# A change to a kernel

A Trainium2 kernel in raw Bass. Each change is traced through the code before it is run; then its result is given, and at the end why.

## The inputs

The reference program's inputs, by name, type and shape:

~~~text
x: float32 [6250, 128]
src: int32 [106250]
dst: int32 [106250]
edge_attr_32: float32 [106250, 32]
edge_weight: float32 [106250]
L0_gnn_w1: float32 [128, 128]
L0_gnn_b1: float32 [128]
L0_gnn_w2: float32 [128, 128]
L0_gnn_b2: float32 [128]
L1_gnn_weight: float32 [128, 128]
L1_gnn_att: float32 [1, 4, 64]
L1_gnn_bias: float32 [128]
L2_gnn_W1_w: float32 [128, 128]
L2_gnn_W1_b: float32 [128]
L3_gnn_Wq: float32 [128, 128]
L3_gnn_bq: float32 [128]
L3_gnn_Wk: float32 [128, 128]
L3_gnn_bk: float32 [128]
L3_gnn_Wv: float32 [128, 128]
L3_gnn_bv: float32 [128]
L3_gnn_We: float32 [32, 128]
L3_gnn_Wskip: float32 [128, 128]
L3_gnn_bskip: float32 [128]
~~~

## The kernel

This version passes the check below. Parts that the changes do not touch are left out, as marked.

~~~python
from contextlib import ExitStack
import numpy as np
import concourse.bass as bass
import concourse.mybir as mybir
F32 = mybir.dt.float32
BF16 = mybir.dt.bfloat16
I32 = mybir.dt.int32
ALU = mybir.AluOpType
ACT = mybir.ActivationFunctionType
AX_X = mybir.AxisListType.X
P = 128
N_NODES = 6250
N_EDGES = 106250
D = 128
HEADS = 4
HC = D // HEADS
EDGE_DIM = 32
CHUNK = P
GROUP = 8
CHUNKS = -(-N_EDGES // (CHUNK * GROUP)) * GROUP
GROUPS = CHUNKS // GROUP
E_PAD = CHUNKS * CHUNK
RING = 4
ROUNDS = GROUPS // RING
HALF = GROUP // 2
TILES = 52
N_PAD = TILES * P
# ... lines 28 to 31 left out
SUPERS = 8
ROWS = CHUNKS // SUPERS
SUPER_GROUPS = ROWS // GROUP
# ... lines 35 to 40 left out
    def sb(self, ctx, name, shape, dt=F32):
        return ctx.enter_context(self.nc.sbuf_tensor(name, shape, dt))
    def ps(self, ctx, name, shape):
        return ctx.enter_context(self.nc.psum_tensor(name, shape, F32))
    def sem(self, name):
        return self.nc.alloc_semaphore(name)
def wide(ap, n):
    return ap.unsqueeze(2).to_broadcast([ap.shape[0], ap.shape[1], n])
def along(ap, k):
    return ap.unsqueeze(1).to_broadcast([ap.shape[0], k, ap.shape[1]])
def load_bases(eng, regs, base_row, first):
    eng.load(regs, base_row[0:1, bass.ds(first, GROUP)])
    return [eng.snap(r, min_val=0, max_val=N_NODES) for r in regs]
class Kept:
    def __init__(self, core, ctx):
        def sb(name, shape, dt=F32):
            return core.sb(ctx, name, shape, dt)
        self.ident = sb("ident", [P, P])
        self.iota = sb("iota", [P, P])
        self.iota_p = sb("iota_p", [P, 1])
        self.src = sb("src_index", [P, CHUNKS + RING * GROUP], I32)
        self.local = sb("local_dst", [P, CHUNKS + HALF])
        self.base_row = sb("base_row", [1, CHUNKS], I32)
# ... lines 64 to 76 left out
        self.local_rows = dram("local_rows", P, CHUNKS, BF16)
# ... lines 78 to 95 left out
def set_up(core, k, x, src_cols, dst_cols, base_row):
    nc = core.nc
    with ExitStack() as ctx:
        def sb(name, shape, dt=F32):
            return core.sb(ctx, name, shape, dt)
# ... lines 101 to 115 left out
        seen = sb("seen", [P, TILES])
# ... lines 117 to 124 left out
        step = core.sem("setup_vector_step")
# ... lines 126 to 135 left out
        half = CHUNKS // 2
# ... lines 137 to 148 left out
        def _(pool):
# ... lines 150 to 155 left out
            nc.gpsimd.affine_select(out=k.ident[:], in_=k.ident[:], compare_op=ALU.not_equal, fill=1.0,
                                    base=0, pattern=[[-1, P]], channel_multiplier=1).then_inc(made, 1)
# ... lines 158 to 223 left out
def sum_over_edges(core, k, name, table, width, acc, kinds):
    nc = core.nc
    with ExitStack() as ctx:
        rows = core.sb(ctx, f"{name}_rows", [P, RING, GROUP, width])
        index = core.sb(ctx, f"{name}_index", [P, RING, GROUP], I32)
        hot = core.sb(ctx, f"{name}_hot", [P, 2, HALF, P])
        sums = [core.ps(ctx, f"{name}_sums{h}", [P, kinds, HALF, P]) for h in range(2)]
# ... lines 231 to 233 left out
        hot_ready = core.sem(f"{name}_hot_ready")
        summed = core.sem(f"{name}_summed")
        added = core.sem(f"{name}_added")
        FREE, EMPTY = 2 * RING, 2 * HALF
# ... lines 238 to 257 left out
        def _(pe):
            pe.sem_inc(summed, FREE)
            with pe.Fori(0, ROUNDS) as i:
                for r in range(RING):
                    pe.wait_ge(landing[r], i * 16 * GROUP + 16 * GROUP)
                    for h in range(2):
                        pe.wait_ge(hot_ready, i * 2 * RING + (2 * r + h + 1))
                        pe.wait_ge(added, i * 2 * RING * HALF + ((2 * r + h) * HALF + HALF))
                        for c in range(HALF):
                            row = rows[:, r, HALF * h + c, :]
# ... lines 268 to 275 left out
        def _(dve):
            base = [dve.alloc_register(f"{name}_base{c}") for c in range(GROUP)]
            def make_hot(first, h):
                nc.vector.tensor_tensor(hot[:, h, :, :], wide(k.local[:, bass.ds(first, HALF)], P),
                                        along(k.iota[:], HALF), ALU.is_equal).then_inc(hot_ready, 1)
            nc.vector.memset(acc, 0.0).then_inc(added, EMPTY)
            make_hot(0, 0)
            with dve.Fori(0, ROUNDS) as i:
                for r in range(RING):
                    first_node = load_bases(dve, base, k.base_row, i * RING * GROUP + r * GROUP)
                    for h in range(2):
# ... lines 287 to 290 left out
                        for c in range(HALF):
                            dve.wait_ge(added, i * 2 * RING * HALF + (EMPTY + n * HALF + c))
                            at = first_node[HALF * h + c]
                            window = acc[:, :, bass.ds(at, P)]
# ... lines 295 to 299 left out
        self.sem, self.steps = core.sem(name), steps
# ... lines 301 to 308 left out
def propagate_nodes(core, k, acc, table):
    nc = core.nc
    with ExitStack() as ctx:
        features = core.sb(ctx, "hop_features", [P, QUAD * P])
        weighted = core.sb(ctx, "hop_weighted", [P, QUAD, D])
# ... lines 314 to 338 left out
        def _(dve):
# ... lines 340 to 345 left out
            with dve.Fori(0, QUADS) as i:
# ... lines 347 to 353 left out
                nc.vector.tensor_tensor(scaled, scaled, weighted[:], ALU.add).then_inc(mixed.sem, 1)
                mixed.wait(dve, i, 3)
        @block.sync
        def _(sp):
            with sp.Fori(0, QUADS) as i:
                mixed.wait(sp, i, 3)
                sp.dma_start(rows_of(table, i), k.scaled[:, bass.ds(i * QUAD, QUAD), :]).then_inc(stored, 16)
            sp.wait_ge(stored, 16 * QUADS)
class Norm:
# ... lines 363 to 370 left out
    def vector(self, dve, i, vector, v, scalar, s):
# ... lines 372 to 377 left out
        dve.sem_inc(self.held, 1)
# ... lines 379 to 388 left out
    def scalar(self, act, i, vector, v, scalar):
        vector.wait(act, i, v + 2)
        self.nc.scalar.activation(self.deviation[:], self.mean_var[:, :, 1], ACT.Sqrt,
                                  bias=self.eps[:]).then_inc(scalar.sem, 1)
def leave_l0(core, k, ins, acc, x_out, table, dst_table):
    nc = core.nc
    WT = D + 2 * HEADS
    with ExitStack() as ctx:
        def sb(name, shape, dt=F32):
            return core.sb(ctx, f"l0_{name}", shape, dt)
# ... lines 399 to 427 left out
        def _(sp):
# ... lines 429 to 433 left out
            sp.dma_start(att[:].rearrange("p h s c -> p (h s c)"),
                         ins["L1_gnn_att"].rearrange("a h c -> a (h c)").to_broadcast([P, 2 * D])).then_inc(loaded, 16)
            stored.start(sp)
            with sp.Fori(0, QUADS) as i:
# ... lines 438 to 441 left out
                sp.dma_start(rows_of(dst_table, i), h[:, :, D + HEADS:WT]).then_inc(stored.sem, 16)
            stored.wait_before(sp, QUADS, 48)
        @block.vector
        def _(dve):
# ... lines 446 to 448 left out
            nc.vector.tensor_scalar(half_dinv[:], k.dinv[:], 0.5, None, ALU.mult).then_inc(ready, 1)
            dve.wait_ge(loaded, 96)
            heads = w_heads[:, 0:D].rearrange("p (h c) -> p h c", h=HEADS)
            for s in range(2):
                nc.vector.tensor_tensor(product[:], heads, att[:, :, s, :], ALU.mult).then_inc(ready, 1)
                dve.wait_ge(ready, 4 + 2 * s)
                nc.vector.tensor_reduce(w_heads[:, D + HEADS * s:D + HEADS * (s + 1)], product[:], AX_X,
                                        ALU.add).then_inc(ready, 1)
# ... lines 457 to 459 left out
            nc.vector.tensor_tensor(b12[:], w_ps[0:1, D:2 * D], b2[:], ALU.add).then_inc(ready, 1)
# ... lines 461 to 463 left out
            with dve.Fori(0, QUADS) as i:
                tiles = bass.ds(i * QUAD, QUAD)
                T.wait(dve, i, 1)
                nc.vector.tensor_tensor(mix[:], nodes[:], k.scaled[:, tiles, :], ALU.add).then_inc(V.sem, 1)
                V.wait(dve, i, 1)
                nc.vector.tensor_tensor(mix[:], mix[:], wide(half_dinv[:, tiles], D), ALU.mult).then_inc(V.sem, 1)
                V.wait(dve, i, 2)
                nc.vector.scalar_tensor_tensor(out=mix[:], in0=k.x[:, tiles, :], scalar=0.5, in1=mix[:],
                                               op0=ALU.mult, op1=ALU.add).then_inc(V.sem, 1)
                T.wait(dve, i, 3)
                stored.wait_before(dve, i, 48)
                nc.vector.tensor_tensor(z[:], out_ps[:], k.x[:, tiles, :], ALU.add).then_inc(V.sem, 1)
# ... lines 476 to 508 left out
        def _(act):
            A.start(act)
            act.wait_ge(ready, READY)
            with act.Fori(0, QUADS) as i:
                T.wait_before(act, i, 1)
                nc.scalar.copy(features[:], acc[:, 0, bass.ds(i * (QUAD * P), QUAD * P)]).then_inc(A.sem, 1)
                T.wait(act, i, 2)
                nc.scalar.activation(relu_t[:].rearrange("p (t n) -> p t n", t=QUAD), turned_ps[:],
                                     ACT.Relu).then_inc(A.sem, 1)
# ... lines 518 to 524 left out
def mark_segments(core, k, dst_line):
    nc = core.nc
    with ExitStack() as ctx:
        def sb(name, shape, dt=F32):
            return core.sb(ctx, f"mark_{name}", shape, dt)
        names = [sb(n, [ROWS, SUPERS, P], I32) for n in ("before", "here", "after")]
        values = [sb(n, [ROWS, SUPERS, P]) for n in ("before_f", "here_f", "after_f")]
        local = sb("local", [ROWS, SUPERS, P], BF16)
        row_keeps = sb("row_keeps", [ROWS, 2, SUPERS])
        level_ps = core.ps(ctx, "mark_level", [HEADS, 2, SUPERS, P])
        loaded, step, turned, stored = (core.sem(f"mark_{n}") for n in ("loaded", "step", "turned", "stored"))
# ... lines 536 to 538 left out
        def _(sp):
            for n in range(3):
                sp.dma_start(names[n][:], dst_line[n:n + E_PAD].rearrange("(s p e) -> p s e", s=SUPERS, p=ROWS)
                             ).then_inc(loaded, 16)
            sp.wait_ge(step, 4)
            sp.dma_start(k.local_rows.rearrange("(s p) e -> p s e", p=ROWS), local[:]).then_inc(stored, 16)
            sp.wait_ge(stored, 16)
        @block.vector
        def _(dve):
            dve.wait_ge(loaded, 48)
            for n in range(3):
                nc.vector.tensor_copy(values[n][:], names[n][:]).then_inc(step, 1)
            dve.wait_ge(step, 3)
            before, here, after = (v[:] for v in values)
            first = values[1][:, :, 0:1].to_broadcast([ROWS, SUPERS, P])
            nc.vector.tensor_tensor(local[:], here, first, ALU.subtract).then_inc(step, 1)
            nc.vector.tensor_tensor(k.goes_on[:], here, before, ALU.is_equal).then_inc(step, 1)
            nc.vector.tensor_tensor(k.stays[:], here, after, ALU.is_equal).then_inc(step, 1)
            nc.vector.tensor_tensor(k.ends[:], here, after, ALU.not_equal).then_inc(step, 1)
            dve.wait_ge(step, 7)
            nc.vector.tensor_scalar(k.reset[:], k.goes_on[:], -1.0, BIG, ALU.add, ALU.mult).then_inc(step, 1)
            nc.vector.tensor_reduce(row_keeps[:, 0, :], k.goes_on[:], AX_X, ALU.min).then_inc(step, 1)
            nc.vector.tensor_reduce(row_keeps[:, 1, :], k.stays[:], AX_X, ALU.min).then_inc(step, 1)
            nc.vector.memset(k.heads_on[:], 1.0).then_inc(step, 1)
            dve.wait_ge(turned, 1)
            nc.vector.tensor_copy(k.row_goes_on[:], level_ps[:, 0, :, 0:ROWS]).then_inc(step, 1)
            nc.vector.tensor_copy(k.row_stays[:], level_ps[:, 1, :, 0:ROWS]).then_inc(step, 1)
            dve.wait_ge(step, 13)
            nc.vector.tensor_scalar(k.row_reset[:], k.row_goes_on[:], -1.0, BIG, ALU.add, ALU.mult
                                    ).then_inc(step, 1)
        @block.gpsimd
        def _(pool):
            pool.wait_ge(step, 11)
            nc.gpsimd.affine_select(out=k.heads_on[:], in_=k.heads_on[:], compare_op=ALU.is_ge, fill=0.0,
                                    base=0, pattern=[[1, D]], channel_multiplier=-HC).then_inc(heads_cut, 1)
            pool.wait_ge(heads_cut, 1)
            nc.gpsimd.affine_select(out=k.heads_on[:], in_=k.heads_on[:], compare_op=ALU.is_ge, fill=0.0,
                                    base=HC - 1, pattern=[[-1, D]], channel_multiplier=HC).then_inc(heads_cut, 1)
        @block.tensor
        def _(pe):
            pe.wait_ge(step, 10)
            for kind in range(2):
                for s in range(SUPERS):
                    keeps = row_keeps[:, kind, s:s + 1].to_broadcast([ROWS, HEADS])
                    mm = nc.tensor.transpose(level_ps[:, kind, s, 0:ROWS], keeps, k.ident[0:ROWS, 0:ROWS])
            mm.then_inc(turned, 1)
class SegmentSoftmax:
# ... lines 586 to 588 left out
    def __init__(self, core, k, ctx, name, scale):
        def sb(n, shape, dt=F32):
            return core.sb(ctx, f"{name}_{n}", shape, dt)
        self.nc, self.k, self.scale = core.nc, k, scale
        self.logits = sb("logits", [P, ROWS, HEADS])
# ... lines 594 to 626 left out
    def vector(self, dve, s):
        nc, k, V, T, A = self.nc, self.k, self.V, self.T, self.A
        reset, goes_on, ends, row_reset, row_goes_on = (
            m[:, bass.ds(s, 1), :].rearrange("p a e -> p (a e)")
            for m in (k.reset, k.goes_on, k.ends, k.row_reset, k.row_goes_on))
        def scans(out, keep, x, initial, op0, op1, back=False):
            for h in range(HEADS):
# ... lines 634 to 636 left out
                first = initial if isinstance(initial, float) else initial[:, h:h + 1]
                last = nc.vector.tensor_tensor_scan(out=o, data0=a, data1=b, initial=first, op0=op0, op1=op1)
            last.then_inc(V.sem, 1)
        def both_ways(x, level, level_back, keep, row_keep, empty, op0, op1, v, t):
# ... lines 641 to 650 left out
            nc.vector.tensor_tensor(self.at_end[:], self.run[:], along(ends, HEADS), ALU.mult).then_inc(V.sem, 1)
            V.wait(dve, s, v + 5)
            scans(self.whole, stays, self.at_end, 0.0, ALU.mult, ALU.add, back=True)
# ... lines 654 to 656 left out
            nc.vector.tensor_tensor_scan(out=level_back[:, 0:ROWS][:, ::-1], data0=row_stays[:, ::-1],
                                         data1=self.level_ps[:, ::-1], initial=level_back[:, ROWS:],
                                         op0=ALU.mult, op1=ALU.add).then_inc(V.sem, 1)
# ... lines 660 to 662 left out
            scans(self.whole, stays, self.at_end, self.carried, ALU.mult, ALU.add, back=True)
        nc.vector.tensor_copy(self.stays[:], k.stays[:, bass.ds(s, 1), :].rearrange("p a e -> p (a e)")
                              ).then_inc(self.copied, 1)
        nc.vector.tensor_copy(self.row_stays[:], k.row_stays[:, bass.ds(s, 1), :].rearrange("p a e -> p (a e)")
# ... lines 667 to 671 left out
        both_ways(self.lg, self.row_max, self.row_max_back, reset, row_reset, -BIG, ALU.add, ALU.max, 1, 1)
# ... lines 673 to 678 left out
        nc.vector.tensor_tensor(self.row_sum[:, 0:1], self.row_sum[:, ROWS:], self.factor[:],
                                ALU.mult).then_inc(V.sem, 1)
        both_ways(self.lg, self.row_sum, self.row_sum_back, goes_on, row_goes_on, 0.0, ALU.mult, ALU.add, 15, 5)
# ... lines 682 to 689 left out
        nc.vector.tensor_tensor(self.lg[:], self.lg[:], self.whole[:], ALU.mult).then_inc(V.sem, 1)
        nc.vector.tensor_tensor(self.factor[:], self.factor[:], self.row_sum[:, 0:1], ALU.mult
# ... lines 692 to 696 left out
    def tensor(self, pe, s):
        nc, k, V, T, A = self.nc, self.k, self.V, self.T, self.A
        V.wait_before(pe, s, self.VECTOR_STEPS)
        for h in range(HEADS):
            mm = nc.tensor.transpose(self.rows_ps[:, h, :], self.logits[:, :, h], k.ident[:])
        mm.then_inc(T.sem, 1)
        def both_ways(level, level_back, v):
# ... lines 704 to 706 left out
            pe.sem_inc(self.held, 1)
# ... lines 708 to 711 left out
            pe.sem_inc(self.held, 1)
            nc.tensor.transpose(self.back_ps, level_back[:, 1:ROWS + 1], k.ident[0:HEADS, 0:HEADS]
                                ).then_inc(T.sem, 1)
        both_ways(self.row_max, self.row_max_back, 1)
        both_ways(self.row_sum, self.row_sum_back, 15)
        V.wait(pe, s, 31)
        nc.tensor.matmul(self.rescale_ps, k.heads_on[:], self.factor[:], start=True, stop=True)
        for h in range(HEADS):
            mm = nc.tensor.transpose(self.weights_ps[:, h, :], self.lg[:, h, :], k.ident[0:ROWS, 0:ROWS])
        mm.then_inc(T.sem, 1)
    def scalar(self, act, s):
        nc, V, T, A = self.nc, self.V, self.T, self.A
        T.wait(act, s, 1)
        nc.scalar.activation(self.lg[:], self.rows_ps, ACT.Copy, scale=self.scale).then_inc(A.sem, 1)
        V.wait(act, s, 13)
        nc.scalar.activation(self.factor[:], self.shift[:], ACT.Exp).then_inc(A.sem, 1)
        V.wait(act, s, 14)
        nc.scalar.activation(self.lg[:], self.lg[:], ACT.Exp).then_inc(A.sem, 1)
def attend(core, k, name, table, width, dst_table, dst_width, acc, scale, edge_attr_t=None, w_edge=None):
    nc = core.nc
    edges = edge_attr_t is not None
    LOOK = 4 if edges else 2
    with ExitStack() as ctx:
        def sb(n, shape, dt=F32):
            return core.sb(ctx, f"{name}_{n}", shape, dt)
        softmax = SegmentSoftmax(core, k, ctx, name, scale)
# ... lines 738 to 752 stand in the diff
        edge_ps = [core.ps(ctx, f"{name}_edge{h}", [P, HALF, D]) for h in range(2)] if edges else None
        staged = core.sem(f"{name}_staged")
# ... lines 755 to 775 stand in the diff
                superchunk(s, True, True)
            superchunk(SUPERS, False, True)
        @block.gpsimd
        def _(pool):
            def gather(i):
                for r in range(RING):
                    pool.wait_ge(staged, i * RING + (r + 1))
                    pool.sem_inc(taken, 1)
                    for c in range(GROUP):
                        nc.gpsimd.indirect_dma_start(
                            out=rows[:, r, c, :], out_offset=None, in_=table,
                            in_offset=bass.IndirectOffsetOnAxis(ap=index[:, r * GROUP + c:r * GROUP + c + 1],
                                                                axis=0)).then_inc(landing[r], 16)
                    if r > 0:
                        pool.wait_ge(landing[r - 1], i * 16 * GROUP + 16 * GROUP)
                        pool.sem_inc(landed, 1)
                    elif not isinstance(i, int):
                        pool.wait_ge(landing[RING - 1], i * 16 * GROUP)
                        pool.sem_inc(landed, 1)
            gather(0)
            with pool.Fori(1, ROUNDS) as i:
                gather(i)
            pool.wait_ge(landing[RING - 1], ROUNDS * 16 * GROUP)
            pool.sem_inc(landed, 1)
        @block.sync
        def _(sp):
# ... lines 802 to 820 stand in the diff
            def stage(group, slot):
                nc.scalar.copy(index[:, bass.ds(slot * GROUP, GROUP)], k.src[:, bass.ds(group * GROUP, GROUP)]
# ... lines 823 to 890 stand in the diff
            over_supers(pe, superchunk)
# ... lines 892 to 957 stand in the diff
                    node = dve.snap(base[0], min_val=0, max_val=N_NODES)
                    if summing:
                        dve.wait_ge(added, s * ROWS + EMPTY)
                    else:
                        dve.wait_ge(added, EMPTY)
                    column = acc[:, 0, bass.ds(node, 1)]
                    nc.vector.tensor_scalar(column, column, softmax.rescale[:], None, ALU.mult
                                            ).then_inc(rescaled, 1)
                    dve.wait_ge(rescaled, s + 1)
            over_supers(dve, superchunk)
            dve.wait_ge(added, EMPTY + CHUNKS)
def leave_l1(core, k, ins, acc, x_in, x_out, table):
    nc = core.nc
    with ExitStack() as ctx:
        def sb(name, shape, dt=F32):
            return core.sb(ctx, f"l1n_{name}", shape, dt)
        bias = sb("bias", [P, D])
        features = sb("features", [P, QUAD * P])
        x = sb("x", [P, QUAD, D])
        z = sb("z", [P, QUAD, D])
        weighted = sb("weighted", [P, QUAD, D + 1])
        norm = Norm(core, ctx, "l1n", z)
        nodes = core.ps(ctx, "l1n_nodes", [P, QUAD, D])
# ... lines 981 to 989 left out
        def _(sp):
            sp.dma_start(bias[:], ins["L1_gnn_bias"].rearrange("(a f) -> a f", a=1).to_broadcast([P, D])
# ... lines 992 to 994 left out
            def store(i):
                V.wait(sp, i, 8)
                sp.dma_start(rows_of(x_out, i), z[:]).then_inc(stored.sem, 16)
                sp.dma_start(rows_of(table, i), weighted[:]).then_inc(stored.sem, 16)
            with sp.Fori(1, QUADS) as i:
# ... lines 1000 to 1005 left out
        def _(dve):
# ... lines 1007 to 1009 left out
            with dve.Fori(0, QUADS) as i:
                inverse = wide(k.deg_inv[:, bass.ds(i * QUAD, QUAD)], D)
# ... lines 1012 to 1014 left out
                nc.vector.tensor_tensor(z[:], nodes[:], x[:], ALU.add).then_inc(V.sem, 1)
                V.wait(dve, i, 1)
                nc.vector.tensor_tensor(z[:], z[:], along(bias[:], QUAD), ALU.add).then_inc(V.sem, 1)
                norm.vector(dve, i, V, 2, A, 2)
                V.wait(dve, i, 6)
                nc.vector.tensor_tensor(weighted[:, :, 0:D], z[:], inverse, ALU.mult).then_inc(V.sem, 1)
                nc.vector.tensor_copy(weighted[:, :, D:D + 1], wide(k.deg_inv[:, bass.ds(i * QUAD, QUAD)], 1)
                                      ).then_inc(V.sem, 1)
        @block.tensor
        def _(pe):
            T.start(pe)
            with pe.Fori(0, QUADS) as i:
# ... lines 1027 to 1032 left out
        def _(act):
            A.start(act)
            act.wait_ge(ready, 1)
            with act.Fori(0, QUADS) as i:
                T.wait_before(act, i, 1)
                nc.scalar.copy(features[:], acc[:, 0, bass.ds(i * (QUAD * P), QUAD * P)]).then_inc(A.sem, 1)
                norm.scalar(act, i, V, 2, A)
def leave_l2(core, k, ins, acc, x_in, table, dst_table, x_skip):
    nc = core.nc
    with ExitStack() as ctx:
        def sb(name, shape, dt=F32):
            return core.sb(ctx, f"l2_{name}", shape, dt)
        w3t = sb("w3t", [P, D])
        bias = sb("bias", [P, D])
# ... lines 1047 to 1073 left out
        def _(sp):
            sp.dma_start(w3t[:], ins["w3_t"]).then_inc(loaded, 16)
            sp.dma_start(bias[:], ins["L2_gnn_W1_b"].rearrange("(a f) -> a f", a=1).to_broadcast([P, D])
# ... lines 1077 to 1083 left out
            def store(i):
# ... lines 1085 to 1088 left out
                sp.dma_start(rows_of(dst_table, i), heads[:, :, 2 * D:3 * D]).then_inc(stored.sem, 16)
                sp.dma_start(rows_of(x_skip[:, D:2 * D], i), heads[:, :, 3 * D:]).then_inc(stored.sem, 16)
            with sp.Fori(1, QUADS) as i:
# ... lines 1092 to 1097 left out
        def _(dve):
# ... lines 1099 to 1102 left out
            with dve.Fori(0, QUADS) as i:
                T.wait(dve, i, 1)
                dve.wait_ge(x_loaded, i * 16 + 16)
                nc.vector.tensor_tensor(cross[:], nodes[:], x[:], ALU.mult).then_inc(V.sem, 1)
                nc.vector.tensor_copy(n_sum[:], n_ps[:, 0:QUAD]).then_inc(V.sem, 1)
                stored.wait_before(dve, i, 64)
                nc.vector.tensor_tensor(z[:], x[:], along(bias[:], QUAD), ALU.add).then_inc(V.sem, 1)
                V.wait(dve, i, 3)
                nc.vector.tensor_tensor(z[:], z[:], wide(n_sum[:], D), ALU.mult).then_inc(V.sem, 1)
                V.wait(dve, i, 4)
                T.wait(dve, i, 3)
                nc.vector.tensor_tensor(z[:], z[:], out_ps[:], ALU.add).then_inc(V.sem, 1)
                V.wait(dve, i, 5)
                nc.vector.tensor_tensor(z[:], z[:], wide(k.deg_inv[:, bass.ds(i * QUAD, QUAD)], D), ALU.mult
                                        ).then_inc(V.sem, 1)
                V.wait(dve, i, 6)
                nc.vector.scalar_tensor_tensor(out=z[:], in0=z[:], scalar=0.01, in1=z[:], op0=ALU.mult,
                                               op1=ALU.max).then_inc(V.sem, 1)
                V.wait(dve, i, 7)
                nc.vector.tensor_tensor(z[:], z[:], x[:], ALU.add).then_inc(V.sem, 1)
                norm.vector(dve, i, V, 8, A, 4)
        @block.tensor
        def _(pe):
# ... lines 1126 to 1128 left out
            with pe.Fori(0, QUADS) as i:
# ... lines 1130 to 1155 left out
        def _(act):
            A.start(act)
            act.wait_ge(ready, 1)
            with act.Fori(0, QUADS) as i:
                T.wait_before(act, i, 1)
                nc.scalar.copy(features[:], acc[:, 0, bass.ds(i * (QUAD * P), QUAD * P)]).then_inc(A.sem, 1)
                nc.scalar.copy(counts[:], acc[0:1, 1, bass.ds(i * (QUAD * P), QUAD * P)]).then_inc(A.sem, 1)
# ... lines 1163 to 1170 left out
def leave_l3(core, k, acc, x_skip, out):
    nc = core.nc
    with ExitStack() as ctx:
        def sb(name, shape, dt=F32):
            return core.sb(ctx, f"l3n_{name}", shape, dt)
# ... lines 1176 to 1200 left out
        def _(dve):
            V.start(dve)
            nc.vector.memset(norm.eps[:], EPS).then_inc(ready, 1)
            with dve.Fori(0, QUADS) as i:
# ... lines 1205 to 1207 left out
                nc.vector.tensor_tensor(z[:], nodes[:], x[:, :, D:2 * D], ALU.add).then_inc(V.sem, 1)
                V.wait(dve, i, 1)
                nc.vector.scalar_tensor_tensor(out=z[:], in0=z[:], scalar=0.0, in1=x[:, :, 0:D], op0=ALU.max,
                                               op1=ALU.add).then_inc(V.sem, 1)
# ... lines 1212 to 1222 left out
        def _(act):
            A.start(act)
            act.wait_ge(ready, 1)
            with act.Fori(0, QUADS) as i:
                T.wait_before(act, i, 1)
                nc.scalar.copy(features[:], acc[:, 0, bass.ds(i * (QUAD * P), QUAD * P)]).then_inc(A.sem, 1)
                norm.scalar(act, i, V, 2, A)
def build(nc, ins, out):
    core = Core(nc)
    with ExitStack() as ctx:
        k = Kept(core, ctx)
        with ExitStack() as l0:
            k.x = core.sb(l0, "x_nodes", [P, TILES, D])
            k.scaled = core.sb(l0, "x_scaled", [P, TILES, D])
            acc = core.sb(l0, "l0_acc", [P, 1, N_PAD])
# ... lines 1238 to 1244 left out
        with ExitStack() as l1:
            acc = core.sb(l1, "l1_acc", [P, 1, N_PAD])
            attend(core, k, "l1", k.table1, D + HEADS, k.dst1, HEADS, acc[:], 1.0)
            leave_l1(core, k, ins, acc, k.x1, k.x2, k.table2)
        with ExitStack() as l2:
            acc = core.sb(l2, "l2_acc", [P, 2, N_PAD])
            sum_over_edges(core, k, "l2", k.table2, D + 1, acc[:], 2)
            leave_l2(core, k, ins, acc, k.x2, k.table3, k.dst3, k.x_skip)
        with ExitStack() as l3:
            acc = core.sb(l3, "l3_acc", [P, 1, N_PAD])
# ... lines 1255 to 1283 left out
~~~

## The check

Each version is built for the chip and then run in the instruction-level simulator with its race detector on. The run must end, and the outputs must be finite and agree with the reference within bounds. A version can fail by a data race, a semaphore race, a deadlock, NaN or inf, wrong values, a read of memory that it has not written, or a refusal by the build. The simulator fills memory that was never written with NaN and refuses most reads of bytes that still belong to an earlier tile. The race detector takes semaphore waits and drains, with what follows from them, as order. Queue order serves between TensorE's matmuls and transposes, except in the row-tile case below; on another engine it does not order a compute instruction's write after an earlier compute instruction's read, whatever the distance. It also counts as data races, when nothing orders them, two engines on one PSUM bank and 32-partition quadrant, reads included; two matmuls from different row tiles of one tiling mode into one bank and quadrant; and two Pool instructions in which different Q7 cores both read or both write the same 16 partitions, the cores being counted from each operand's start partition. A wait on an engine's compute instruction covers its earlier compute instructions. Most reads of SBUF or PSUM bytes last written under another tensor's name are refused, padding included.

## Change 1, to the kernel above

~~~diff
--- before.py
+++ after.py
@@ -738,15 +738,14 @@
         rows = sb("rows", [P, RING, GROUP, width])
         kept = sb("kept", [P, ROWS, D])
         index = sb("index", [P, RING * GROUP], I32)
-        target = sb("target", [P, 2 * HALF, dst_width])
-        local_all = sb("local_all", [P, 2, HALF * P], BF16)
-        distance = sb("distance", [P, 2, HALF * P])
-        pick = sb("pick", [P, 2, HALF, P])
+        target = sb("target", [P, 2, 2, HALF, dst_width])
+        local_all = sb("local_all", [P, 2, 2, HALF * P], BF16)
+        distance = sb("distance", [P, HALF * P])
+        pick = sb("pick", [P, 2, 2, HALF, P])
         hot = sb("hot", [P, 2, HALF, P])
         message = sb("message", [P, 2, HALF, D])
-        minus_p = sb("minus_p", [P, 1])
         key = sb("key", [P, 2, HALF, D if edges else HEADS])
-        attr = sb("attr", [EDGE_DIM, 2, HALF * P]) if edges else None
+        attr = sb("attr", [EDGE_DIM, 2, 2, HALF * P]) if edges else None
         we = sb("we", [EDGE_DIM, D]) if edges else None
         sums = [core.ps(ctx, f"{name}_sums{h}", [P, 1, HALF, P]) for h in range(2)]
         seen = [core.ps(ctx, f"{name}_seen{h}", [P, HALF, D]) for h in range(2)]
@@ -755,21 +754,31 @@
         taken = core.sem(f"{name}_taken")
         landing = [core.sem(f"{name}_landing{r}") for r in range(RING)]
         landed = core.sem(f"{name}_landed")
-        windows = [core.sem(f"{name}_windows{h}") for h in range(2)]
-        constant = core.sem(f"{name}_constant")
+        windows = [[core.sem(f"{name}_windows{w}{h}") for h in range(2)] for w in range(2)]
         we_loaded = core.sem(f"{name}_we_loaded")
         distance_ready = core.sem(f"{name}_distance")
         picked = core.sem(f"{name}_pick")
         values_kept = core.sem(f"{name}_values_kept")
         looked = core.sem(f"{name}_looked")
         logit = core.sem(f"{name}_logit_steps")
-        prepared = core.sem(f"{name}_prepared")
+        weighted = core.sem(f"{name}_weighted")
+        spread = core.sem(f"{name}_hot_distance")
+        hot_ready = core.sem(f"{name}_hot_ready")
         summed = core.sem(f"{name}_summed")
         added = core.sem(f"{name}_added")
         rescaled = core.sem(f"{name}_rescaled")
         EMPTY = 2 * HALF
         DMAS = HALF + (2 if edges else 1)
+        PAIRS = (SUPER_GROUPS - 1) // 2
         block = ctx.enter_context(nc.Block())
+        def over_groups(eng, s, group):
+            def at(g, w, n):
+                G = eng.snap(s * SUPER_GROUPS + g, min_val=0, max_val=GROUPS + SUPER_GROUPS - 1)
+                group(G, g, w, n)
+            at(0, 1, s * (PAIRS + 1))
+            with eng.Fori(0, PAIRS) as pair:
+                at(pair * 2 + 1, 0, s * PAIRS + pair)
+                at(pair * 2 + 2, 1, s * (PAIRS + 1) + (pair + 1))
         def over_supers(eng, superchunk):
             superchunk(0, True, False)
             with eng.Fori(1, SUPERS) as s:
@@ -802,19 +811,22 @@
             base = [sp.alloc_register(f"{name}_sp_base{c}") for c in range(GROUP)]
             if edges:
                 sp.dma_start(we[:], w_edge).then_inc(we_loaded, 16)
-            with sp.Fori(0, GROUPS) as i:
-                first_node = load_bases(sp, base, k.base_row, i * GROUP)
+            def load_windows(G, g, w, n):
+                first_node = load_bases(sp, base, k.base_row, G * GROUP)
                 for h in range(2):
-                    sp.wait_ge(looked, i * 2 + (h + 1))
-                    local = k.local_rows[bass.ds(i * GROUP + HALF * h, HALF), :]
-                    sp.dma_start(local_all[:, h, :], local.rearrange("(a c) e -> a (c e)", a=1)
-                                 .to_broadcast([P, HALF * P])).then_inc(windows[h], 16)
+                    sp.wait_ge(looked, G * 2 + (h + 3 if isinstance(g, int) else h + 1))
+                    local = k.local_rows[bass.ds(G * GROUP + HALF * h, HALF), :]
+                    sp.dma_start(local_all[:, w, h, :], local.rearrange("(a c) e -> a (c e)", a=1)
+                                 .to_broadcast([P, HALF * P])).then_inc(windows[w][h], 16)
                     if edges:
-                        sp.dma_start(attr[:, h, :], edge_attr_t[:, bass.ds(i * (GROUP * P) + HALF * h * P, HALF * P)]
-                                     ).then_inc(windows[h], 16)
+                        sp.dma_start(attr[:, w, h, :],
+                                     edge_attr_t[:, bass.ds(G * (GROUP * P) + HALF * h * P, HALF * P)]
+                                     ).then_inc(windows[w][h], 16)
                     for c in range(HALF):
-                        sp.dma_start(target[:, HALF * h + c, :],
-                                     dst_table[bass.ds(first_node[HALF * h + c], P), :]).then_inc(windows[h], 16)
+                        sp.dma_start(target[:, w, h, c, :],
+                                     dst_table[bass.ds(first_node[HALF * h + c], P), :]).then_inc(windows[w][h], 16)
+            with sp.Fori(0, SUPERS) as s:
+                over_groups(sp, s, load_windows)
         @block.scalar
         def _(act):
             act.sem_inc(values_kept, 1)
@@ -823,68 +835,87 @@
                                ).then_inc(staged, 1)
             for g in range(RING - 1):
                 stage(g, g)
-            act.wait_ge(constant, 1)
+            def make_pick(G, w, n, h):
+                act.wait_ge(windows[w][h], n * (16 * DMAS) + 16 * DMAS)
+                act.wait_ge(picked, G * 2 + (h + 1))
+                nc.scalar.activation(distance[:], local_all[:, w, h, :], ACT.Abs, bias=k.iota_p[:], scale=-1.0
+                                     ).then_inc(distance_ready, 1)
+                act.wait_ge(distance_ready, G * 2 + (h + 1))
+                nc.scalar.activation(pick[:, w, h, :, :].rearrange("p c e -> p (c e)"), distance[:],
+                                     ACT.Relu, bias=1.0, scale=-1.0).then_inc(picked, 1)
+            def make_hot(B, h):
+                act.wait_ge(summed, B * 2 + (h + 1))
+                for c in range(HALF):
+                    mark = nc.scalar.activation(hot[:, h, c, :], k.iota[:], ACT.Abs, scale=-1.0,
+                                                bias=k.local[:, bass.ds(B * GROUP + (HALF * h + c), 1)])
+                mark.then_inc(spread, 1)
+                act.wait_ge(spread, B * 2 + (h + 1))
+                half = hot[:, h, :, :].rearrange("p c n -> p (c n)")
+                nc.scalar.activation(half, half, ACT.Relu, bias=1.0, scale=-1.0).then_inc(hot_ready, 1)
             def superchunk(s, gathered, summing):
-                if not gathered:
-                    return
-                with act.Fori(0, SUPER_GROUPS) as g:
-                    G = act.snap(s * SUPER_GROUPS + g, min_val=0, max_val=GROUPS - 1)
-                    act.wait_ge(logit, G * (2 * LOOK) + 2 * LOOK)
-                    if not edges:
-                        act.wait_ge(values_kept, G + 1)
-                    stage(G + (RING - 1), act.snap((G + (RING - 1)) & (RING - 1), min_val=0, max_val=RING - 1))
-                    for h in range(2):
-                        act.wait_ge(windows[h], G * (16 * DMAS) + 16 * DMAS)
-                        act.wait_ge(looked, G * 2 + (h + 1))
-                        nc.scalar.activation(distance[:, h, :], local_all[:, h, :], ACT.Abs, bias=minus_p[:]
-                                             ).then_inc(distance_ready, 1)
-                        act.wait_ge(distance_ready, G * 2 + (h + 1))
-                        nc.scalar.activation(pick[:, h, :, :].rearrange("p c e -> p (c e)"), distance[:, h, :],
-                                             ACT.Relu, bias=1.0, scale=-1.0).then_inc(picked, 1)
-                    if not edges:
+                def group(G, g, w, n):
+                    if gathered:
+                        for h in range(2):
+                            act.wait_ge(looked, G * 2 + (h + 3 if isinstance(g, int) else h + 1))
+                            make_pick(G, w, n, h)
+                        act.wait_ge(logit, G * (2 * LOOK) + 2 * LOOK)
+                        if not edges:
+                            act.wait_ge(values_kept, G + 1)
+                        stage(G + (RING - 1), act.snap((G + (RING - 1)) & (RING - 1), min_val=0, max_val=RING - 1))
+                    if summing:
+                        B = act.snap(G - SUPER_GROUPS, min_val=0, max_val=GROUPS - 1)
+                        for h in range(2):
+                            make_hot(B, h)
+                    if gathered and not edges:
                         act.wait_ge(landed, G + 1)
                         slot = act.snap(G & (RING - 1), min_val=0, max_val=RING - 1)
                         if summing:
-                            act.wait_ge(prepared, (G - SUPER_GROUPS) * 4 + 4)
+                            act.wait_ge(weighted, B * 2 + 2)
                         nc.scalar.copy(kept[:, bass.ds(g * GROUP, GROUP), :],
                                        rows[:, bass.ds(slot, 1), :, 0:D].rearrange("p a c f -> p (a c) f")
                                        ).then_inc(values_kept, 1)
-                softmax.scalar(act, s)
+                over_groups(act, s, group)
+                if gathered:
+                    softmax.scalar(act, s)
+            act.sem_inc(picked, 1)
             softmax.A.start(act)
             over_supers(act, superchunk)
         @block.tensor
         def _(pe):
-            pe.sem_inc(looked, 2)
+            pe.sem_inc(looked, 4)
             pe.sem_inc(summed, 2)
             softmax.T.start(pe)
             if edges:
                 pe.wait_ge(we_loaded, 16)
-            def look(G, h):
-                pe.wait_ge(windows[h], G * (16 * DMAS) + 16 * DMAS)
-                pe.wait_ge(picked, G * 2 + (h + 1))
+            def look(G, w, n, h):
+                pe.wait_ge(windows[w][h], n * (16 * DMAS) + 16 * DMAS)
+                pe.wait_ge(picked, G * 2 + (h + 2))
                 pe.wait_ge(logit, G * (2 * LOOK) + (h + 1) * LOOK)
                 for c in range(HALF):
-                    mm = nc.tensor.matmul(seen[h][:, c, 0:dst_width], pick[:, h, c, :],
-                                          target[:, HALF * h + c, :], start=True, stop=True)
+                    mm = nc.tensor.matmul(seen[h][:, c, 0:dst_width], pick[:, w, h, c, :],
+                                          target[:, w, h, c, :], start=True, stop=True)
                     if edges:
-                        mm = nc.tensor.matmul(edge_ps[h][:, c, :], attr[:, h, c * P:(c + 1) * P], we[:],
+                        mm = nc.tensor.matmul(edge_ps[h][:, c, :], attr[:, w, h, c * P:(c + 1) * P], we[:],
                                               start=True, stop=True)
                 mm.then_inc(looked, 1)
-            def sum_up(G, h):
-                pe.wait_ge(prepared, G * 4 + (2 * h + 2))
-                pe.wait_ge(added, G * (2 * HALF) + (HALF * h + HALF))
+            def sum_up(B, h):
+                pe.wait_ge(hot_ready, B * 2 + (h + 1))
+                pe.wait_ge(weighted, B * 2 + (h + 1))
+                pe.wait_ge(added, B * (2 * HALF) + (HALF * h + HALF))
                 for c in range(HALF):
                     mm = nc.tensor.matmul(sums[h][:, 0, c, :], message[:, h, c, :], hot[:, h, c, :],
                                           start=True, stop=True)
                 mm.then_inc(summed, 1)
             def superchunk(s, gathered, summing):
-                with pe.Fori(0, SUPER_GROUPS) as g:
-                    G = pe.snap(s * SUPER_GROUPS + g, min_val=0, max_val=GROUPS + SUPER_GROUPS - 1)
-                    for h in range(2):
-                        if gathered:
-                            look(G, h)
-                        if summing:
-                            sum_up(G - SUPER_GROUPS, h)
+                def group(G, g, w, n):
+                    if gathered:
+                        for h in range(2):
+                            look(G, w, n, h)
+                    if summing:
+                        B = pe.snap(G - SUPER_GROUPS, min_val=0, max_val=GROUPS - 1)
+                        for h in range(2):
+                            sum_up(B, h)
+                over_groups(pe, s, group)
                 if gathered:
                     pe.wait_ge(logit, s * (SUPER_GROUPS * 2 * LOOK) + (SUPER_GROUPS * 2 + 2) * LOOK)
                     softmax.tensor(pe, s)
@@ -892,66 +923,84 @@
         @block.vector
         def _(dve):
             base = [dve.alloc_register(f"{name}_base{c}") for c in range(GROUP)]
-            nc.vector.tensor_scalar(minus_p[:], k.iota_p[:], -1.0, None, ALU.mult).then_inc(constant, 1)
             nc.vector.memset(acc, 0.0).then_inc(added, EMPTY)
             dve.sem_inc(logit, 2 * LOOK)
             softmax.start_vector(dve)
-            def prepare(G, g, h):
-                dve.wait_ge(summed, G * 2 + (h + 1))
-                nc.vector.tensor_tensor(hot[:, h, :, :], wide(k.local[:, bass.ds(G * GROUP + HALF * h, HALF)], P),
-                                        along(k.iota[:], HALF), ALU.is_equal).then_inc(prepared, 1)
+            def weigh(B, g, h):
+                dve.wait_ge(summed, B * 2 + (h + 1))
                 weight = softmax.weights[:, :, bass.ds(g * GROUP + HALF * h, HALF)].rearrange("p h j -> p j h")
                 nc.vector.tensor_tensor(message[:, h, :, :].rearrange("p j (h c) -> p j h c", h=HEADS),
                                         kept[:, bass.ds(g * GROUP + HALF * h, HALF), :]
                                         .rearrange("p j (h c) -> p j h c", h=HEADS),
                                         weight.unsqueeze(3).to_broadcast([P, HALF, HEADS, HC]),
-                                        ALU.mult).then_inc(prepared, 1)
-            def look(G, g, h, slot, summing):
-                dve.wait_ge(looked, G * 2 + (h + 3))
+                                        ALU.mult).then_inc(weighted, 1)
+            def look(G, g, h, slot, summing, step):
                 row = rows[:, bass.ds(slot, 1), HALF * h:HALF * (h + 1), :].rearrange("p a c f -> p (a c) f")
                 logits = softmax.logits[:, bass.ds(g * GROUP + HALF * h, HALF), :]
                 done = G * (2 * LOOK) + (2 + h) * LOOK
+                if step == 1:
+                    if h == 0:
+                        dve.wait_ge(landed, G + 1)
+                    dve.wait_ge(looked, G * 2 + (h + 5))
                 if not edges:
-                    nc.vector.tensor_tensor(key[:, h, :, :], row[:, :, D:D + HEADS], seen[h][:, :, 0:HEADS],
-                                            ALU.add).then_inc(logit, 1)
+                    if step == 1:
+                        nc.vector.tensor_tensor(key[:, h, :, :], row[:, :, D:D + HEADS], seen[h][:, :, 0:HEADS],
+                                                ALU.add).then_inc(logit, 1)
+                    else:
+                        dve.wait_ge(logit, done + 1)
+                        nc.vector.scalar_tensor_tensor(out=logits, in0=key[:, h, :, :], scalar=0.2,
+                                                       in1=key[:, h, :, :], op0=ALU.mult, op1=ALU.max
+                                                       ).then_inc(logit, 1)
+                elif step == 1:
+                    nc.vector.tensor_tensor(key[:, h, :, :], row[:, :, 0:D], edge_ps[h][:], ALU.add
+                                            ).then_inc(logit, 1)
+                elif step == 2:
+                    if summing:
+                        dve.wait_ge(weighted, (G - SUPER_GROUPS) * 2 + (h + 1))
+                    nc.vector.tensor_tensor(kept[:, bass.ds(g * GROUP + HALF * h, HALF), :], row[:, :, D:2 * D],
+                                            edge_ps[h][:], ALU.add).then_inc(logit, 1)
+                elif step == 3:
                     dve.wait_ge(logit, done + 1)
-                    nc.vector.scalar_tensor_tensor(out=logits, in0=key[:, h, :, :], scalar=0.2,
-                                                   in1=key[:, h, :, :], op0=ALU.mult, op1=ALU.max
-                                                   ).then_inc(logit, 1)
-                    return
-                nc.vector.tensor_tensor(key[:, h, :, :], row[:, :, 0:D], edge_ps[h][:], ALU.add).then_inc(logit, 1)
-                if summing:
-                    dve.wait_ge(prepared, (G - SUPER_GROUPS) * 4 + (2 * h + 2))
-                nc.vector.tensor_tensor(kept[:, bass.ds(g * GROUP + HALF * h, HALF), :], row[:, :, D:2 * D],
-                                        edge_ps[h][:], ALU.add).then_inc(logit, 1)
-                dve.wait_ge(logit, done + 1)
-                nc.vector.tensor_tensor(key[:, h, :, :], key[:, h, :, :], seen[h][:], ALU.mult).then_inc(logit, 1)
-                dve.wait_ge(logit, done + 3)
-                nc.vector.tensor_reduce(logits, key[:, h, :, :].rearrange("p j (h c) -> p j h c", h=HEADS), AX_X,
-                                        ALU.add).then_inc(logit, 1)
-            def add(G, h, first_node):
-                dve.wait_ge(summed, G * 2 + (h + 3))
-                for c in range(HALF):
-                    dve.wait_ge(added, G * (2 * HALF) + (EMPTY + HALF * h + c))
-                    window = acc[:, :, bass.ds(first_node[HALF * h + c], P)]
-                    nc.vector.tensor_tensor(window, window, sums[h][:, :, c, :], ALU.add).then_inc(added, 1)
+                    nc.vector.tensor_tensor(key[:, h, :, :], key[:, h, :, :], seen[h][:], ALU.mult
+                                            ).then_inc(logit, 1)
+                else:
+                    dve.wait_ge(logit, done + 3)
+                    nc.vector.tensor_reduce(logits, key[:, h, :, :].rearrange("p j (h c) -> p j h c", h=HEADS),
+                                            AX_X, ALU.add).then_inc(logit, 1)
+            def add(B, h, c, first_node):
+                if c == 0:
+                    dve.wait_ge(summed, B * 2 + (h + 3))
+                dve.wait_ge(added, B * (2 * HALF) + (EMPTY + HALF * h + c))
+                window = acc[:, :, bass.ds(first_node[HALF * h + c], P)]
+                nc.vector.tensor_tensor(window, window, sums[h][:, :, c, :], ALU.add).then_inc(added, 1)
             def superchunk(s, gathered, summing):
-                with dve.Fori(0, SUPER_GROUPS) as g:
-                    G = dve.snap(s * SUPER_GROUPS + g, min_val=0, max_val=GROUPS + SUPER_GROUPS - 1)
+                def group(G, g, w, n):
                     if gathered:
                         slot = dve.snap(G & (RING - 1), min_val=0, max_val=RING - 1)
-                    if summing:
-                        B = dve.snap(G - SUPER_GROUPS, min_val=0, max_val=GROUPS - 1)
-                        first_node = load_bases(dve, base, k.base_row, B * GROUP)
-                    for h in range(2):
-                        if summing:
-                            prepare(B, g, h)
-                        if gathered:
-                            if h == 0:
-                                dve.wait_ge(landed, G + 1)
-                            look(G, g, h, slot, summing)
-                        if summing:
-                            add(B, h, first_node)
+                        look_step = lambda h, step: look(G, g, h, slot, summing, step)
+                    else:
+                        look_step = lambda h, step: None
+                    if not summing:
+                        for step in range(1, LOOK + 1):
+                            look_step(0, step)
+                            look_step(1, step)
+                        return
+                    B = dve.snap(G - SUPER_GROUPS, min_val=0, max_val=GROUPS - 1)
+                    weigh(B, g, 0)
+                    look_step(0, 1)
+                    weigh(B, g, 1)
+                    look_step(0, 2)
+                    first_node = load_bases(dve, base, k.base_row, B * GROUP)
+                    if edges:
+                        look_step(0, 3)
+                        between = [(0, 4), (1, 1), (1, 2), (1, 3), (1, 4)]
+                    else:
+                        between = [(1, 1), (1, 2)]
+                    for n in range(GROUP):
+                        add(B, n // HALF, n % HALF, first_node)
+                        if n < len(between):
+                            look_step(*between[n])
+                over_groups(dve, s, group)
                 if gathered:
                     softmax.vector(dve, s)
                     dve.load([base[0]], k.base_row[0:1, bass.ds(s * ROWS, 1)])
~~~

### Trace

Step 1. Hunks in order.
- Buffers: `target`, `local_all`, `pick` and `attr` gain a window index w. `distance` loses its half index. `minus_p` goes.
- Semaphores: `windows[w][h]` replaces `windows[h]`. `constant` and `prepared` go. `weighted`, `spread` and `hot_ready` arrive.
- `over_groups` runs group 0 apart (w=1), then `PAIRS` pairs (w=0, then w=1).
- sync: `load_windows` uses the new index and new `looked` thresholds.
- scalar: `make_pick` uses `k.iota_p` with scale -1, and `make_hot` builds `hot` here.
- tensor: `looked` starts at 4, `picked` thresholds move by one, and both looks come before both sums.
- vector: `weigh` replaces `prepare`. `look` is split into steps, interleaved over h when not summing. `add` is per chunk.

Step 2. Constants. CHUNKS = 104*8 = 832, GROUPS = 104, ROWS = 104, SUPER_GROUPS = 13, PAIRS = 6. Groups 0, 1..11 odd and 2..12 even give w = 1, 0, 1. Per superchunk w=1 serves 7 groups and w=0 serves 6, so n = s*7, s*6+pair and s*7+pair+1 number each window's loads without gaps. At s=7, pair=5 the last values are 47 for w=0 and 55 for w=1, matching 48 and 56 loads.

Step 3. Can a window be overwritten too soon? look(G,h) brings `looked` to 4+2G+h+1. For g=0 the same w=1 served G-1 (old g=12), needing 4+2(G-1)+h+1 = 2G+h+3, which is the int branch. For even g≥2 the previous user is G-2, needing 2G+h+1, the other branch. For g=1 the previous w=0 user is G-3, so 2G+h+1 is more than enough. First trips: G=0 asks 3 and 4, G=1 asks 3 and 4, all met by the initial 4. G=2 asks 5, which is look(0,0). `local_all` is read by Abs, which precedes the Relu behind `picked`, which look awaits, so `looked` covers it too.

Step 4. `distance` is now single. `act.wait_ge(picked, G * 2 + (h + 1))` with an initial 1 means the previous Relu has finished: G=0 h=0 needs 1, G=0 h=1 needs 2. PE's `G * 2 + (h + 2)` is the matching Relu. |p - local| equals the former |local - p|. A [P,1] bias from `k.iota_p` or `k.local` is a legal pointer operand for an ACTIVATE.

Step 5. `hot` on the scalar engine. make_hot(B,h) waits `summed` 2B+h+1. With initial 2, sum_up(B-1,h) gives 2+2(B-1)+h+1 = 2B+h+1. The Relu in place waits `spread`. sum_up waits both `hot_ready` and `weighted` at 2B+h+1. weigh waits the same `summed`, so `message` is free.

Step 6. Space. For edges the growth is target 4096, local_all 2048, pick 4096, attr 4096, distance -2048, about 12 KiB per partition. The visible buffers of that attend plus its accumulator come to about 156 KB. The dtypes of several kept masks and most softmax buffers are left out, so the total cannot be formed. `eng.snap` now also receives a plain integer (s=0, g=0); the builder's treatment of that is not shown.

Step 7. The interleaved `look` without edges, LOOK=2, superchunk 0. Increments after the base 4G+4 are (0,1), (1,1), (0,2), (1,2), written (h, step). PE's look(G+1,0) waits 4(G+1)+2, the base plus 2, which is after (0,1), the only reader of `seen[0]`. look(G+1,1) waits for all four. Is `key[0]` rewritten while (0,2) reads it? (1,2) waits `done + 1` = base+3, which is (0,2), and the next (0,1) follows that wait on the same engine. `key[1]` is freed through look(G+1,1), which waits base+4. This variant holds.

Step 8. The same loop with edges, LOOK=4. `for step in range(1, LOOK + 1): look_step(0, step); look_step(1, step)` issues (0,1), (1,1), (0,2), (1,2), (0,3), (1,3), (0,4), (1,4). For G=0, `logit` starts at 8, so these bring it to 9, 10, 11, 12, 13, 14, 15, 16. Inside the vector engine: (0,3) waits done+1 = 9; (1,3) waits 13, which is (0,3) itself and covers (1,1); (0,4) waits 11 but follows the wait for 13; (1,4) waits 15, which covers (1,3). So its own reads of `key` are in order.

Step 9. Does PE still wait for the readers of `seen[0]`? `pe.wait_ge(logit, G * (2 * LOOK) + (h + 1) * LOOK)` for G=1, h=0 asks 8+4 = 12. Formerly the first four increments of a group were all of half 0. Now 12 is reached at (1,2), before (0,3), which is `tensor_tensor(key[:, h, :, :], key[:, h, :, :], seen[h][:], ALU.mult)` and reads all of `seen[0]`. look(1,0) then writes `seen[0]` by matmul, one bank on all quadrants. For the middle trip G=6, look(6,0) asks 52. Group 5 runs 49..56, its (0,3) being 53. The gap is the same.

Step 10. Does another wait close it? look(1,0) also waits `windows[0][0]`, whose loads depend only on `looked` ≥ 3, and `picked` ≥ 4. The pick of group 1 comes after the scalar engine's wait in group 0, `logit` ≥ G*8+8 = 8, the initial value. That engine therefore learns nothing of group 0's vector work. look(1,0) follows look(0,1), which waits `logit` 8. No chain leads from (0,3) of group 0 to look(1,0). The Trainium skill's PSUM page names TensorE write against VectorE access of one bank and quadrant as a collision that the chip does not arbitrate. The lost order is thus both a write after an unordered read and a bank conflict. Half 1 is safe: look(1,1) asks 16, everything.

Step 11. Remaining places. When summing, the vector engine takes all four steps of half 0 before half 1, so thresholds regain their meaning; the fault is confined to superchunk 0 with edges. Deadlock there: PE runs look(G,0), look(G,1), then sums; the vector's weighs precede its looks and its adds wait for sums already enabled; the scalar's make_hot needs only `summed` of B-1. No cycle appears. Edge `kept` writes wait `weighted` 2B+h+1, and the non-edge copy waits 2B+2.

Step 12. Weighing. The unformed SBUF total and the integer snap are possible build refusals without evidence. The missing order on `seen[0]` follows from printed lines on every schedule, from the first edge group pair onward. The edge-free attend should go through, and the edge attend should be reported as a data race between the vector read of `seen[0]` and PE's next look.

Verdict before the run: it fails with a data race (chance of passing: 4 in 100).

### Result

The version failed with a data race.

~~~text
PsumBankConflict: PSUM bank conflict (core 0): PE WRITE(l3_seen0) and the earlier DVE READ(l3_seen0) both use PSUM bank 4, partitions 0-31, and nothing orders them: the earlier instruction is DVE instruction #6084 and engine PE is only synchronized with DVE instructions through #6083.
Prior Instruction I-8315 : DVE TensorTensor wait:S[l3_logit_steps]>=9 out=[dt.float32@l3_key_set:[[1024, 128], [1, 512]]] in=[dt.float32@l3_key_set:[[1024, 128], [1, 512]], dt.float32@l3_seen0_set:[[512, 128], [1, 512]]] op=AluOpType.mult  update:S[l3_logit_steps]++1
Current Instruction I-7829 :  PE Matmult wait:S[l3_logit_steps]>=R[PE_tmp_7826] out=[dt.float32@l3_seen0_set:[[512, 128], [1, 128]]] in=[dt.float32@l3_target_set:[[2048, 128], [1, 128]], dt.float32@l3_pick_set:[[2048, 128], [1, 128]]] start_tensor_calc=True stop_tensor_calc=True tile_size=(128, 128) tile_position=(0, 0) 
~~~

## Why change 1 failed

Another version passed the same check. Against the failing version:

~~~diff
--- before.py
+++ after.py
@@ -981,9 +981,9 @@
                     else:
                         look_step = lambda h, step: None
                     if not summing:
-                        for step in range(1, LOOK + 1):
-                            look_step(0, step)
-                            look_step(1, step)
+                        for h in range(2):
+                            for step in range(1, LOOK + 1):
+                                look_step(h, step)
                         return
                     B = dve.snap(G - SUPER_GROUPS, min_val=0, max_val=GROUPS - 1)
                     weigh(B, g, 0)
~~~

The rule comes from the message and the check: one PSUM bank and quadrant used by two engines needs an order between them.

With edges, LOOK is 4 and `logit` starts at 8. In superchunk 0 `not summing` holds, and the new loop alternates halves: (half, step) (0,1), (1,1), (0,2), (1,2) bring `logit` to 9, 10, 11, 12, and (0,3) brings it to 13. Step 3 is the multiply that reads `seen[h][:]`. PE's wait `G * (2 * LOOK) + (h + 1) * LOOK` for G=1, h=0 asks 12. That is met by (1,2), one instruction before the read. The message fits: PE is synchronized "through #6083", the read is #6084 and waits for `>=9`, which is done+1 for G=0, h=0. No other wait of that look carries the read: `windows[0][0]` and `picked` rest on earlier events.

The passing kernel had the same PE wait, but its vector `look` issued all four steps of one half together, so 12 meant half 0 was finished. The repair's `for h in range(2):` around the step loop restores this: (0,3) becomes 11 and (0,4) becomes 12. It cures the order.

A chip is exposed too (not run): the PSUM page says a TensorE write against a VectorE read of one bank and quadrant is not arbitrated, and the reader mostly gets wrong data.

The trace in hindsight. Step 9 decided it: it set PE's threshold of 12 against (1,2) and placed the read of `seen[0]` at 13; step 10 ruled out every other chain. Both recount correctly, as do the middle trip's 52 and 53.

Step 11 has one false phrase: "the vector's weighs precede its looks". The code issues `weigh(B, g, 0)`, `look_step(0, 1)`, `weigh(B, g, 1)`, then `look_step(0, 2)`. Its "needs only `summed` of B-1" is also short: `make_hot` waits its own `spread` as well. Neither touches the finding.

Step 6 rested on left-out dtypes and on an unseen builder rule for `eng.snap` of an integer. The result settles both doubts, since the failing version was built and the passing one keeps those lines. The trace named no second fault.

To carry over. When a change interleaves two streams of instructions that increment one semaphore, recount for each waiter on another engine which instruction now meets its threshold, and check that the last reader of the guarded PSUM bank is not after it.
